# A change to a kernel

A Trainium2 kernel in raw Bass. Each change is traced through the code before it is run; then its result is given, and at the end why.

## The inputs

The reference program's inputs, by name, type and shape:

~~~text
x: float32 [3125, 128]
src: int32 [103125]
dst: int32 [103125]
edge_attr_32: float32 [103125, 32]
edge_attr_64: float32 [103125, 64]
edge_weight: float32 [103125]
L0_gnn_weight: float32 [128, 128]
L0_gnn_bias: float32 [128]
L1_gnn_rad_w0: float32 [64, 256]
L1_gnn_rad_b0: float32 [256]
L1_gnn_rad_w1: float32 [256, 128]
L1_gnn_rad_b1: float32 [128]
L1_gnn_sph_w0: float32 [32, 256]
L1_gnn_sph_b0: float32 [256]
L1_gnn_sph_w1: float32 [256, 128]
L1_gnn_sph_b1: float32 [128]
L1_gnn_wq: float32 [128, 128]
L1_gnn_wk: float32 [128, 128]
L1_gnn_wv: float32 [128, 128]
~~~

## The kernel

This version passes the check below. Parts that the changes do not touch are left out, as marked.

~~~python
from contextlib import ExitStack
import concourse.bass as bass
from concourse import mybir
P = 128
WIN = 64
TILES = 4
GE = P * TILES
HEADS, HD = 8, 16
RAD, SPH, HID = 64, 32, 256
EPS = 1e-5
AVG_NEIGHBORS = 16.0
UNROLL = 4
FIRST, LAST = 3, 2
CHUNK = 4
F32 = mybir.dt.float32
F32R = mybir.dt.float32r
BF16 = mybir.dt.bfloat16
I32 = mybir.dt.int32
ALU = mybir.AluOpType
ACT = mybir.ActivationFunctionType
AX = mybir.AxisListType
class Step:
    def __init__(self, c, unroll=1, i=0, p=0, total=0):
        self.c, self.unroll, self.i, self.p, self.total = c, unroll, i, p, total
    @property
    def n(self):
        return self.i * self.unroll + self.c
    @property
    def tick(self):
        return self.p * self.total + self.n
    def before(self, k):
        return isinstance(self.n, int) and self.n < k
    def is_last(self, k=1):
        return isinstance(self.n, int) and self.n >= self.total - k
    def slot(self, k):
        return self.c % k
    def round(self, k):
        per_pass = (self.total - self.slot(k) + k - 1) // k
        return self.p * per_pass + self.i * (self.unroll // k) + self.c // k
    def __add__(self, d):
        return Step(self.c + d, self.unroll, self.i, self.p, self.total)
    def __sub__(self, d):
        return self + (-d)
class MlpSemaphores:
    def __init__(self, sem, sems, w):
        self.s_x = sems(f"s_x_{w}_", 2)
        self.s_hi = sem(f"s_hi_{w}")
        self.s_lo = sem(f"s_lo_{w}")
        self.s_l1 = sem(f"s_l1_{w}")
        self.s_silu = sem(f"s_silu_{w}")
        self.s_w = sem(f"s_w_{w}")
def run_steps(eng, total, step, p=0):
    turns = (total - FIRST - LAST) // UNROLL
    assert FIRST + turns * UNROLL + LAST == total and turns > 0
    for c in range(FIRST):
        step(Step(c, p=p, total=total))
    with eng.Fori(0, turns) as i:
        for j in range(UNROLL):
            step(Step(FIRST + j, UNROLL, i, p, total))
    for c in range(total - LAST, total):
        step(Step(c, p=p, total=total))
def at(eng, value):
    return value if isinstance(value, int) else eng.snap(value)
def ds(start, size):
    return bass.DynSlice(start, size)
def build(nc, x, x_pad, src_idx, src_e, dst_e, dst_row, dst_first, cut_e, rad_t, sph_t, w_l0, b_l0, rad_w0, rad_b0,
          rad_w1, rad_b1, sph_w0, sph_b0, sph_w1, sph_b1, wq, wk, wv, out):
    N, D = x.shape
    NB = x_pad.shape[1]
    NP = NB * P
    G = dst_row.shape[0]
    COLS = G * TILES
    WINDOWS = NP // WIN
    PAIRS = G // 2
    DEG_COLS = 18
    DEG_STEPS = -(-COLS // DEG_COLS)
    DEG_STEPS += (FIRST + LAST - DEG_STEPS) % UNROLL
    CHUNKS = -(-NB // CHUNK)
    XS_DVE = 0, NB * 3 // 10, NB * 6 // 10
    XS_ACT = NB * 6 // 10, NB * 8 // 10, NB
    HI = NP // WIN
    with ExitStack() as ctx:
        def sb(name, shape, dt=F32):
            return ctx.enter_context(nc.sbuf_tensor(name, shape, dt))
        def sem(name):
            return ctx.enter_context(nc.semaphore(name))
        def sems(name, k):
            return [sem(f"{name}{i}") for i in range(k)]
        first_d = nc.dram_tensor("first_d", (1, PAIRS), F32).ap()
        relrow_d = nc.dram_tensor("relrow_d", (G, GE), BF16).ap()
        xs_d = nc.dram_tensor("xs_d", (NP, D), F32).ap()
        kv_d = nc.dram_tensor("kv_d", (NP, 2 * D), F32).ap()
        w_d = nc.dram_tensor("w_d", (PAIRS * P, TILES * D), F32).ap()
        q_d = nc.dram_tensor("q_d", (3, NP + WIN, D), BF16).ap()
# ... lines 95 to 99 left out
        onehot_t = sb("onehot_t", [P, 2, GE], BF16)
        relrow_sb = sb("relrow_sb", [P, 4, GE], BF16)
        qwin = sb("qwin", [P, 2, 2, D], BF16)
        xraw = sb("xraw", [RAD, 2, 2, GE])
        xsplit = sb("xsplit", [P, 2, 2, GE], F32R)
        hid = sb("hid", [P, 2, 4, GE])
        prod = sb("prod", [P, 2, TILES * D])
        w_sb = sb("w_sb", [P, 2, TILES * D])
        msg = sb("msg", [P, 2, TILES, D])
        red = sb("red", [P, 2, TILES, HEADS])
        alpha = sb("alpha", [P, 2, TILES, HEADS])
        rel0 = sb("rel0", [P, COLS])
        rel = sb("rel", [P, COLS])
        cut = sb("cut", [P, COLS])
        relrow0 = sb("relrow0", [PAIRS, 2, GE])
        relrow = sb("relrow", [PAIRS, 2, GE], BF16)
        base_f = sb("base_f", [P, PAIRS])
        base_i = sb("base_i", [1, PAIRS], I32)
        off = sb("off", [P, 1])
        passes_i = sb("passes_i", [1, 1], I32)
        iota_win = sb("iota_win", [P, WIN])
        iota_part = sb("iota_part", [P, 1])
        ident = sb("ident", [P, P])
# ... lines 123 to 131 left out
        w0_hi = sb("w0_hi", [P, 2, HID], F32R)
        w0_lo = sb("w0_lo", [P, 2, HID], F32R)
# ... lines 134 to 154 left out
        dst_f = sb("dst_f", [P, COLS])
        xs_sb = gath[:, :, :].rearrange("p a b -> p (a b)")[:, 0:NB * D].rearrange("p (b f) -> p b f", b=NB)
        x_raw = hid[:, :, :, :].rearrange("p a b c -> p (a b c)")[:, 0:NB * D].rearrange("p (b f) -> p b f", b=NB)
        kv_out = gath[:, :, :].rearrange("p c (b f) -> p c b f", b=CHUNK)
        def blocks(c):
            return range(CHUNK * c, min(NB, CHUNK * (c + 1)))
        bank = [ctx.enter_context(nc.psum_tensor(f"bank{i}", [P, 512], F32)) for i in range(8)]
        hid_ps = bank[0:4]
        w_ps = bank[4]
        q_ps = bank[5:7]
        sum_ps = bank[7]
        sum1_ps = bank[5:7]
        s_dst = sem("s_dst")
        s_src = sem("s_src")
        s_wts = sem("s_wts")
        s_const = sem("s_const")
        s_first = sem("s_first")
        s_firstb = sem("s_firstb")
        s_pre = sem("s_pre")
        s_set = sem("s_set")
        s_viol = sem("s_viol")
        s_hot = sem("s_hot")
# ... lines 177 to 184 left out
        s_hot1 = sem("s_hot1")
# ... lines 186 to 198 left out
        s_trc = sem("s_trc")
# ... lines 200 to 206 left out
        s_projc = sem("s_projc")
# ... lines 208 to 212 left out
        s_idx2 = sems("s_idx2_", 4)
        s_gath2 = sems("s_gath2_", 4)
        s_rr = sems("s_rr", 2)
        s_qw = sems("s_qw", 2)
        mlp1, mlp2 = MlpSemaphores(sem, sems, 1), MlpSemaphores(sem, sems, 2)
# ... lines 218 to 227 left out
        s_sum2 = sem("s_sum2")
# ... lines 229 to 239 left out
        WEIGHTS = 16 * 19
        def chunks_in(slot, k):
            return len(range(slot, CHUNKS, k))
        block = ctx.enter_context(nc.Block())
        def passes(eng):
            return eng.value_load(passes_i[0:1, 0:1], min_val=1, max_val=WINDOWS)
        @block.sync
        def _(sp):
# ... lines 248 to 261 left out
            for j, b in enumerate((rad_b0, sph_b0)):
                sp.dma_start(b0[:, 2 * j:2 * j + 2], b.rearrange("(c p) -> p c", p=P),
                             allow_slow_non_contiguous=True).then_inc(s_wts, 16)
            for j, w in enumerate((rad_w1, sph_w1)):
                sp.dma_start(w1[:, 2 * j:2 * j + 2, :], w.rearrange("(c p) f -> p c f", p=P)).then_inc(s_wts, 16)
# ... lines 267 to 283 left out
            n_pass = passes(sp)
            def load_features(s, mlp, odd):
                edge = at(sp, (s.n * 2 + odd) * GE)
                if not s.before(2):
                    sp.wait_ge(mlp.s_lo, (s - 2).tick + 1)
                sp.dma_start(xraw[:, s.slot(2), 0, :], rad_t[:, ds(edge, GE)]).then_inc(mlp.s_x[s.slot(2)], 16)
                for j in range(2):
                    sp.dma_start(xraw[j * SPH:(j + 1) * SPH, s.slot(2), 1, :],
                                 sph_t[:, ds(edge, GE)]).then_inc(mlp.s_x[s.slot(2)], 16)
            def load_idx(s, s_idx, s_gath):
                first = at(sp, s.n * 2)
                if not s.before(4):
                    for j in range(2):
                        sp.wait_ge(s_gath[2 * s.slot(2) + j], ((s - 4).round(2) + 1) * 16 * TILES)
                sp.dma_start(idx[:, s.slot(4), :].rearrange("p (j t) -> p j t", j=2),
                             src_idx[:, ds(first, 2), :]).then_inc(s_idx[s.slot(4)], 16)
            def store_weights(s):
                row = at(sp, s.n * P)
                sp.wait_ge(s_wcopy, s.tick + 1)
                sp.dma_start(w_d[ds(row, P), :],
                             w_sb[:, s.slot(2), :]).then_inc(s_wstore[s.slot(2)], 16)
            def sweep1(s):
                load_idx(s, s_idx1, s_gath1)
                load_features(s, mlp1, 0)
                if not s.before(3):
                    store_weights(s - 3)
                if s.is_last():
                    store_weights(s - 2)
                    store_weights(s - 1)
                    store_weights(s)
# ... lines 314 to 320 left out
            for c in range(CHUNKS):
                n, rows = len(blocks(c)), slice(blocks(c)[0] * P, (blocks(c)[-1] + 1) * P)
                sp.wait_ge(s_projc, blocks(c)[-1] // 2 + 1)
                sp.dma_start(kv_d[rows, :].rearrange("(b p) f -> p b f", p=P),
                             kv_out[:, c % 4, 0:n, :]).then_inc(s_kvt[c % 4], 16)
                sp.wait_ge(s_lo, c + 1)
                for part in range(3):
# ... lines 328 to 330 left out
                    if c == 1:
                        sp.dma_start(q_d[part, NP:NP + WIN, :],
                                     q_parts[0:WIN, 1, part, 0:D]).then_inc(s_qt[1], 16)
            def sweep2(s):
                a, h = s.slot(2), slice(2 * s.slot(2), 2 * s.slot(2) + 2)
                load_idx(s, s_idx2, s_gath2)
                if s.before(1):
                    load_features(s, mlp2, 1)
                    load_features(s + 1, mlp2, 1)
                elif not s.before(2):
                    load_features(s, mlp2, 1)
                if s.before(1):
                    sp.wait_ge(s_pass2, s.p * 4 + 2)
                    sp.dma_start(relrow_d.rearrange("(p j) e -> p j e", j=2), relrow[:, :, :]).then_inc(s_relrow, 16)
                    sp.wait_ge(s_relrow, s.p * 16 + 16)
                row, first = at(sp, s.n * P), at(sp, s.n * 2)
                if not s.before(2):
                    sp.wait_ge(s_hott, (s - 2).tick * 2 + 2)
                sp.dma_start(relrow_sb[:, h, :],
                             relrow_d[ds(first, 2), :].partition_broadcast(P)).then_inc(s_rr[a], 16)
                base = sp.value_load(base_i[0:1, ds(s.n, 1)], min_val=0, max_val=NP - 1)
                if not s.before(2):
                    sp.wait_ge(s_q, (s - 2).tick * 2 + 2)
                if s.before(1):
                    for j in range(4):
                        sp.wait_ge(s_qt[j], 48 * (chunks_in(j, 4) + (j == 1)))
                for part, to in enumerate((qwin[0:WIN, a, 0, :], qwin[WIN:2 * WIN, a, 0, :], qwin[0:WIN, a, 1, :])):
                    sp.dma_start(to, q_d[part, ds(base, WIN), :]).then_inc(s_qw[a], 16)
                if not s.before(2):
                    sp.wait_ge(s_qkw, (s - 2).tick * 2 + 1)
                sp.dma_start(w_sb[:, a, :],
                             w_d[ds(row, P), :]).then_inc(s_wload[a], 16)
            with sp.Fori(0, n_pass) as p:
                run_steps(sp, PAIRS, sweep2, p)
                sp.wait_ge(s_acc2, p * PAIRS + PAIRS)
                sp.sem_inc(s_sp_pass, 1)
            for c in range(CHUNKS):
                sp.wait_ge(s_fnorm, blocks(c)[-1] + 1)
                full = [b for b in blocks(c) if (b + 1) * P <= N]
                if full:
                    sp.dma_start(out[full[0] * P:(full[-1] + 1) * P, :].rearrange("(b p) f -> p b f", p=P),
                                 nodes[:, full[0]:full[-1] + 1, :]).then_inc(s_out, 16)
            if N % P:
# ... lines 374 to 376 left out
        def _(pool):
            pool.iota(iota_tmp[:, :, :], [[1, WIN], [0, DEG_COLS]], base=0, channel_multiplier=0,
                      allow_small_or_imprecise_dtypes=True).then_inc(s_const, 1)
            pool.memset(dig[:, :, COLS:DEG_STEPS * DEG_COLS], 255.0).then_inc(s_const, 1)
            pool.iota(iota_win[:, :], [[1, WIN]], base=0, channel_multiplier=0,
                      allow_small_or_imprecise_dtypes=True).then_inc(s_const, 1)
            pool.wait_ge(s_const, 3)
            for j in range(P // WIN):
                pool.iota(iota_part[j * WIN:(j + 1) * WIN, :], [[0, 1]], base=0, channel_multiplier=1,
                          allow_small_or_imprecise_dtypes=True).then_inc(s_const, 1)
            pool.wait_ge(s_const, 5)
            pool.memset(ones[:, :], 1.0).then_inc(s_const, 1)
# ... lines 389 to 394 left out
            done = [0]
            def step(ins):
                done[0] += 1
                ins.then_inc(s_set, 1)
                return done[0]
            def step_wait(v):
                pool.wait_ge(s_set, v)
# ... lines 402 to 440 left out
            pool.wait_ge(s_xs, 64)
            def gather(s, s_idx, s_gath, used, table, width):
                pool.wait_ge(s_idx[s.slot(4)], s.round(4) * 16 + 16)
                for j in range(2):
                    k = 2 * s.slot(2) + j
                    if not s.before(2):
                        pool.wait_ge(*used(s - 2, j))
                    pool.sem_inc(s_go, 1)
                    for t in range(TILES):
                        pool.indirect_dma_start(gath[:, k, t * width:(t + 1) * width], None, table,
                                                bass.IndirectOffsetOnAxis(ap=idx[:, s.slot(4), j * TILES + t:j * TILES + t + 1], axis=0)
                                                ).then_inc(s_gath[k], 16)
            def used1(s, j):
                return s_sum1, s.tick + 1
            def used2(s, j):
                return s_msg, s.tick * 2 + j + 1
            with pool.Fori(0, n_pass) as p:
                run_steps(pool, PAIRS, lambda s: gather(s, s_idx1, s_gath1, used1, xs_d, D), p)
                pool.wait_ge(s_acc1, p * PAIRS + PAIRS)
            pool.wait_ge(s_conv, CHUNKS)
            pool.memset(acc[:, :], 0.0).then_inc(s_clear, 1)
            for j in range(4):
                pool.wait_ge(s_kvt[j], 16 * chunks_in(j, 4))
            with pool.Fori(0, n_pass) as p:
                run_steps(pool, PAIRS, lambda s: gather(s, s_idx2, s_gath2, used2, kv_d, 2 * D), p)
                pool.wait_ge(s_acc2, p * PAIRS + PAIRS)
        @block.scalar
        def _(act):
            act.wait_ge(s_pre, PRE.deg)
            act.activation(dinv[:, :], dinv[:, :], ACT.Sqrt).then_inc(s_degp, 1)
            act.wait_ge(s_wts, WEIGHTS)
            act.wait_ge(s_pre, PRE.dinv)
            for b in range(XS_ACT[0], NB):
                act.activation(xs_sb[:, b, :], x_raw[:, b, :], ACT.Copy, scale=dinv[:, b:b + 1]).then_inc(s_xsa, 1)
            act.wait_ge(s_set, SET.all)
            act.wait_ge(s_xsa, NB - XS_ACT[0])
            act.wait_ge(s_pre, PRE.passes)
            n_pass = passes(act)
            def split_hi(s, mlp):
                act.wait_ge(mlp.s_x[s.slot(2)], (s.round(2) + 1) * 48)
                if not s.before(2):
                    act.wait_ge(mlp.s_l1, ((s - 2).tick + 1) * 4)
                act.activation(xsplit[0:RAD, s.slot(2), :, :], xraw[:, s.slot(2), :, :], ACT.Copy).then_inc(mlp.s_hi, 1)
            def silu(s, mlp):
                for c in range(4):
                    act.wait_ge(mlp.s_l1, s.tick * 4 + c + 1)
                    if c == 0 and not s.before(2):
                        act.wait_ge(mlp.s_w, (s - 2).tick + 1)
                    act.activation(hid[:, s.slot(2), c, :], hid_ps[c][:, :], ACT.Silu,
                                   bias=b0[:, c:c + 1]).then_inc(mlp.s_silu, 1)
            def activate(s, mlp):
                if s.before(1):
                    split_hi(s, mlp)
                    split_hi(s + 1, mlp)
                    silu(s, mlp)
                if not s.is_last(2):
                    split_hi(s + 2, mlp)
                if not s.is_last():
                    silu(s + 1, mlp)
            def sweep1(s):
                activate(s, mlp1)
                act.wait_ge(mlp1.s_w, s.tick + 1)
                if not s.before(2):
                    act.wait_ge(s_wstore[s.slot(2)], ((s - 2).round(2) + 1) * 16)
                act.activation(w_sb[:, s.slot(2), :], w_ps[:, :], ACT.Copy).then_inc(s_wcopy, 1)
            with act.Fori(0, n_pass) as p:
                run_steps(act, PAIRS, sweep1, p)
                for j in range(2):
                    act.wait_ge(s_wstore[j], (p + 1) * 16 * ((PAIRS + 1 - j) // 2))
                act.wait_ge(s_acc1, p * PAIRS + PAIRS)
            def root(c, s_var, s_std):
                act.wait_ge(s_var, c + 1)
                r = rstd[:, blocks(c)[0]:blocks(c)[-1] + 1]
                act.activation(r, r, ACT.Sqrt).then_inc(s_std, 1)
            def scaled(c, s_shift, s_norm):
                act.wait_ge(s_shift, c + 1)
                for b in blocks(c):
                    act.activation(nodes[:, b, :], nodes[:, b, :], ACT.Identity, bias=shift[:, b:b + 1],
                                   scale=rstd[:, b:b + 1]).then_inc(s_norm, 1)
            def copy_transposes(c):
                act.wait_ge(s_tr, c + 1)
                if c >= 2:
                    act.wait_ge(s_proj, blocks(c - 2)[-1] + 1)
                cols = slice(0, len(blocks(c)) * P)
                act.activation(x_t[:, c % 2, cols], bank[2 + c % 2][:, cols], ACT.Copy).then_inc(s_trc, 1)
            def q_hi(c):
                cols = slice(0, len(blocks(c)) * D)
                act.wait_ge(s_projq, c + 1)
                if c >= 4:
                    act.wait_ge(s_qt[c % 4], 48 * (c // 4) + (48 if c % 4 == 1 else 0))
                act.activation(q_parts[:, c % 4, 0, cols], bank[4 + c % 2][:, cols], ACT.Copy).then_inc(s_hi, 1)
            def q_mid(c):
                cols = slice(0, len(blocks(c)) * D)
                act.wait_ge(s_rest, c + 1)
                act.activation(q_parts[:, c % 4, 1, cols], q_rest[:, cols], ACT.Copy).then_inc(s_mid, 1)
            def copy_kv(c):
                if c >= 4:
                    act.wait_ge(s_kvt[c % 4], c // 4 * 16)
                for b in blocks(c)[::2]:
                    n = min(2, NB - b)
                    act.wait_ge(s_proj, b + n)
                    act.activation(kv_out[:, c % 4, b % CHUNK:b % CHUNK + n, :].rearrange("p b f -> p (b f)"),
                                   bank[6 + b // 2 % 2][:, 0:n * 2 * D], ACT.Copy).then_inc(s_projc, 1)
            root(0, s_var, s_std)
            root(1, s_var, s_std)
            scaled(0, s_shift, s_norm)
            for c in range(CHUNKS + 1):
                if c < CHUNKS:
                    copy_transposes(c)
                if c >= 1:
                    q_hi(c - 1)
                if c + 1 < CHUNKS:
                    scaled(c + 1, s_shift, s_norm)
                if c >= 1:
                    copy_kv(c - 1)
                    q_mid(c - 1)
                if c + 2 < CHUNKS:
                    root(c + 2, s_var, s_std)
            with act.Fori(0, n_pass) as p:
                run_steps(act, PAIRS, lambda s: activate(s, mlp2), p)
                act.wait_ge(s_acc2, p * PAIRS + PAIRS)
            root(0, s_fvar, s_fstd)
            root(1, s_fvar, s_fstd)
            for c in range(CHUNKS):
                scaled(c, s_fshift, s_fnorm)
                if c + 2 < CHUNKS:
                    root(c + 2, s_fvar, s_fstd)
        @block.tensor
        def _(pe):
            def count(s):
                b = s.slot(4)
                pe.wait_ge(s_hot, s.n + 1)
                for t in range(DEG_COLS):
                    one = isinstance(s.n, int)
                    mm = pe.matmul(bank[1][0:WIN, 0:HI], lo_hot[:, b, :, t], hi_hot[:, b, :, t],
                                   start=(one and s.n == 0 and t == 0),
                                   stop=(one and s.n == DEG_STEPS - 1 and t == DEG_COLS - 1),
                                   skip_group_check=True)
                mm.then_inc(s_degmm, 1)
            run_steps(pe, DEG_STEPS, count)
            pe.wait_ge(s_const, 9)
            pe.wait_ge(s_pre, PRE.viol)
            pe.matmul(bank[0][:, 0:1], ones[:, :], small[:, 2:3], start=True, stop=True).then_inc(s_viol, 1)
            pe.wait_ge(s_pre, PRE.passes)
            n_pass = passes(pe)
            pe.wait_ge(s_wts, WEIGHTS)
            pe.wait_ge(s_set, SET.all)
            pe.wait_ge(s_b1, 16)
            def layer1(s, mlp):
                b = s.slot(2)
                pe.wait_ge(mlp.s_lo, s.tick + 1)
                for c in range(4):
                    if not s.before(1):
                        pe.wait_ge(mlp.s_silu, (s - 1).tick * 4 + c + 1)
                    m, cols = c // 2, slice((c % 2) * P, (c % 2) * P + P)
                    mm = pe.matmul(hid_ps[c][:, :], w0_hi[:, m, cols], xsplit[:, b, m, :], start=True, stop=(m == 1))
                    if m == 0:
                        mm = pe.matmul(hid_ps[c][:, :], w0_lo[:, m, cols], xsplit[:, b, m, :], start=False, stop=True)
                    mm.then_inc(mlp.s_l1, 1)
            def layer2(s, mlp, s_read, per_step):
                b = s.slot(2)
                if not s.before(1):
                    pe.wait_ge(s_read, s.tick * per_step)
                pe.matmul(w_ps[:, :], ones_bf[:, :], b1_bf[:, :], start=True, stop=False, skip_group_check=True)
                for c in range(4):
                    pe.wait_ge(mlp.s_silu, s.tick * 4 + c + 1)
                    for t in range(TILES):
                        mm = pe.matmul(w_ps[:, t * D:(t + 1) * D], hid[:, b, c, t * P:(t + 1) * P], w1[:, c, :],
                                       start=False, stop=(c == 3), skip_group_check=True)
                mm.then_inc(mlp.s_w, 1)
            def sum1(s):
                b = s.slot(2)
                pe.wait_ge(s_hot1, s.tick + 1)
                if not s.before(2):
                    pe.wait_ge(s_acc1, (s - 2).tick + 1)
                for j in range(2):
                    k = 2 * b + j
                    pe.wait_ge(s_gath1[k], (s.round(2) + 1) * 16 * TILES)
                    for t in range(TILES):
                        mm = pe.matmul(sum1_ps[b][:, 0:WIN], gath[:, k, t * D:(t + 1) * D],
                                       onehot[:, b, j * TILES + t, :], start=(j == 0 and t == 0),
                                       stop=(j == 1 and t == TILES - 1))
                mm.then_inc(s_sum1, 1)
            def sweep1(s):
                if s.before(1):
                    layer1(s, mlp1)
                if not s.is_last():
                    layer1(s + 1, mlp1)
                layer2(s, mlp1, s_wcopy, 1)
                sum1(s)
            with pe.Fori(0, n_pass) as p:
                run_steps(pe, PAIRS, sweep1, p)
                pe.wait_ge(s_acc1, p * PAIRS + PAIRS)
                pe.wait_ge(s_wcopy, p * PAIRS + PAIRS)
            def convolve(c):
                if c >= 2:
                    pe.wait_ge(s_row, blocks(c - 2)[-1] + 1)
                for b in blocks(c):
                    at = b % CHUNK * D
                    mm = pe.matmul(bank[c % 2][:, at:at + D], acc[:, b * P:(b + 1) * P], w_l0_sb[:, :],
                                   start=True, stop=True, skip_group_check=True)
                mm.then_inc(s_conv, 1)
            def transpose(c):
                if c >= 2:
                    pe.wait_ge(s_trc, c - 1)
                for b in blocks(c):
                    pe.wait_ge(s_norm, b + 1)
                    at = b % CHUNK * P
                    mm = pe.transpose(bank[2 + c % 2][:, at:at + P], nodes[:, b, :], ident[:, :])
                mm.then_inc(s_tr, 1)
            def project(c):
                pe.wait_ge(s_trc, c + 1)
                if c >= 2:
                    pe.wait_ge(s_rest, c - 1)
                for b in blocks(c):
                    at = b % CHUNK * P
                    mm = pe.matmul(bank[4 + c % 2][:, at:at + D], x_t[:, c % 2, at:at + P], wqkv[:, 0:D],
                                   start=True, stop=True, skip_group_check=True)
                mm.then_inc(s_projq, 1)
                for b in blocks(c):
                    if b >= 4 and b % 2 == 0:
                        pe.wait_ge(s_projc, b // 2 - 1)
                    at, to = b % CHUNK * P, b % 2 * 2 * D
                    pe.matmul(bank[6 + b // 2 % 2][:, to:to + 2 * D], x_t[:, c % 2, at:at + P], wqkv[:, D:3 * D],
                              start=True, stop=True, skip_group_check=True).then_inc(s_proj, 1)
            convolve(0)
            convolve(1)
# ... lines 668 to 673 left out
            project(CHUNKS - 1)
            pe.wait_ge(s_projc, (NB + 1) // 2)
            def expand_q(s, j):
                pe.wait_ge(s_hott, s.tick * 2 + j + 1)
                if j == 0:
                    pe.wait_ge(s_qw[s.slot(2)], (s.round(2) + 1) * 48)
                if not s.before(1):
                    pe.wait_ge(s_qk, (s - 1).tick * 2 + j + 1)
                for t in range(TILES):
                    to, edges = q_ps[j][:, t * D:(t + 1) * D], slice(t * P, (t + 1) * P)
                    pe.matmul(to, onehot_t[:, j, edges], qwin[:, s.slot(2), 0, :], start=True, stop=False,
                              skip_group_check=True)
                    mm = pe.matmul(to, onehot_t[0:WIN, j, edges], qwin[0:WIN, s.slot(2), 1, :], start=False, stop=True,
                                   skip_group_check=True)
                mm.then_inc(s_q, 1)
            def sum2(s, j):
                pe.wait_ge(s_msg, s.tick * 2 + j + 1)
                if j == 0 and not s.before(1):
                    pe.wait_ge(s_acc2, s.tick)
                for t in range(TILES):
                    mm = pe.matmul(sum_ps[:, 0:WIN], msg[:, j, t, :], onehot[:, s.slot(2), j * TILES + t, :],
                                   start=(j == 0 and t == 0), stop=(j == 1 and t == TILES - 1),
                                   skip_group_check=True)
                mm.then_inc(s_sum2, 1)
            def sweep2(s):
                if s.before(1):
                    layer1(s, mlp2)
                    expand_q(s, 0)
                    expand_q(s, 1)
                if not s.is_last():
                    layer1(s + 1, mlp2)
                if not s.before(1):
                    sum2(s - 1, 1)
                layer2(s, mlp2, s_qkw, 2)
                if not s.is_last():
                    expand_q(s + 1, 0)
                sum2(s, 0)
                if not s.is_last():
                    expand_q(s + 1, 1)
                else:
                    sum2(s, 1)
            with pe.Fori(0, n_pass) as p:
                run_steps(pe, PAIRS, sweep2, p)
                pe.wait_ge(s_acc2, p * PAIRS + PAIRS)
            for c in range(CHUNKS):
                if c >= 2:
                    pe.wait_ge(s_frow, c - 1)
                for b in blocks(c):
                    at = b % CHUNK * P
                    mm = pe.transpose(bank[c % 2][:, at:at + P], acc[:, b * P:(b + 1) * P], ident[:, :])
                mm.then_inc(s_ftr, 1)
        @block.vector
        def _(dve):
            done = [0]
            def pre(ins):
                done[0] += 1
                ins.then_inc(s_pre, 1)
                return done[0]
            def pre_wait(v):
                dve.wait_ge(s_pre, v)
            def pair_bcast(row):
                return row.unsqueeze(2).to_broadcast([P, PAIRS, 2 * TILES])
            def by_pair(t):
                return t.rearrange("p (g t) -> p g t", t=2 * TILES)
# ... lines 738 to 745 left out
            def hots(s):
                b = s.slot(4)
                if not s.before(4):
                    dve.wait_ge(s_degmm, (s - 4).n + 1)
                for j, (hot, w) in enumerate(((lo_hot, WIN), (hi_hot, HI))):
                    digits = dig[:, j, ds(s.n * DEG_COLS, DEG_COLS)].unsqueeze(1).to_broadcast([P, w, DEG_COLS])
                    last = dve.tensor_tensor(hot[:, b, :, :], digits, iota_dig[:, 0:w, :], ALU.is_equal)
                last.then_inc(s_hot, 1)
# ... lines 754 to 800 left out
            def start_pass(p, s_pass, rows):
                steps = 4 if rows else 3
                if rows:
                    dve.tensor_scalar(relrow[:, :, :], relrow0[:, :, :], off[0:PAIRS, 0:1], None,
                                      ALU.subtract).then_inc(s_pass, 1)
                dve.tensor_scalar(base_i[:, :], base_f[0:1, :], off[0:1, 0:1], None, ALU.add).then_inc(s_pass, 1)
                dve.tensor_scalar(rel[:, :], rel0[:, :], off[:, 0:1], None, ALU.subtract).then_inc(s_pass, 1)
                dve.wait_ge(s_pass, p * steps + steps - 1)
                dve.tensor_scalar(off[:, :], off[:, :], float(WIN), None, ALU.add).then_inc(s_pass, 1)
                dve.wait_ge(s_pass, p * steps + steps)
            def one_hot(s):
                at = rel[:, ds(s.n * 2 * TILES, 2 * TILES)].unsqueeze(2).to_broadcast([P, 2 * TILES, WIN])
                nodes_in = iota_win[:, :].unsqueeze(1).to_broadcast([P, 2 * TILES, WIN])
                return dve.tensor_tensor(onehot[:, s.slot(2), :, :], at, nodes_in, ALU.is_equal)
            def split_lo(s, mlp):
                dve.wait_ge(mlp.s_hi, s.tick + 1)
                dve.tensor_tensor(xsplit[RAD:P, s.slot(2), :, :], xraw[:, s.slot(2), :, :],
                                  xsplit[0:RAD, s.slot(2), :, :].bitcast(F32), ALU.subtract).then_inc(mlp.s_lo, 1)
            bases = [None] * UNROLL
            def load_base(s):
                if isinstance(s.n, int):
                    bases[0] = dve.value_load(base_i[0:1, s.n - 1:s.n], min_val=0, max_val=NP - 1)
                elif s.c == FIRST:
                    _, bases[:] = nc.values_load_multi_w_load_instructions(
                        base_i[0:1, ds(s.n - 1, UNROLL)], engines=[mybir.EngineType.DVE], min_val=0, max_val=NP - 1,
                        skip_runtime_bounds_check_because="base_i holds node numbers")
                else:
                    bases.append(bases.pop(0))
            def add_window(s, ps, value, s_sum, s_acc):
                dve.wait_ge(s_sum, value)
                if not s.before(1):
                    dve.wait_ge(s_acc, s.tick)
                here = acc[:, ds(bases[0], WIN)]
                dve.tensor_tensor(here, here, ps[:, 0:WIN], ALU.add).then_inc(s_acc, 1)
            def sweep1(s):
                if not s.before(1):
                    load_base(s)
                if s.before(1):
                    one_hot(s).then_inc(s_hot1, 1)
                    split_lo(s, mlp1)
                    split_lo(s + 1, mlp1)
                if not s.is_last():
                    if not s.before(1):
                        dve.wait_ge(s_sum1, s.tick)
                    one_hot(s + 1).then_inc(s_hot1, 1)
                if not s.before(1):
                    add_window(s - 1, sum1_ps[(s - 1).slot(2)], s.tick, s_sum1, s_acc1)
                if not s.is_last(2):
                    split_lo(s + 2, mlp1)
                if s.is_last():
                    load_base(s + 1)
                    add_window(s, sum1_ps[s.slot(2)], s.tick + 1, s_sum1, s_acc1)
            with dve.Fori(0, n_pass) as p:
                start_pass(p, s_pass1, False)
                run_steps(dve, PAIRS, sweep1, p)
                dve.wait_ge(s_acc1, p * PAIRS + PAIRS)
            def statistics(c, row, s_row, rows_done, s_bn, s_mv):
                own = blocks(c)
                for b in range(own[0], own[-1] + 3):
                    if b in own:
                        row(b)
                    if b - 1 in own:
                        dve.wait_ge(s_row, rows_done(b - 1))
                        dve.bn_stats(stats[:, b - 1, :], nodes[:, b - 1, :]).then_inc(s_bn, 1)
                    if b - 2 in own:
                        dve.wait_ge(s_bn, b - 1)
                        dve.bn_aggr(meanvar[:, b - 2, :], stats[:, b - 2, :]).then_inc(s_mv, 1)
            def variance(c, s_mv, s_var):
                own = slice(blocks(c)[0], blocks(c)[-1] + 1)
                dve.wait_ge(s_mv, own.stop)
                dve.tensor_scalar(rstd[:, own], meanvar[:, own, 1], EPS, None, ALU.add).then_inc(s_var, 1)
            def inverse(c, s_std, s_inv):
                own = slice(blocks(c)[0], blocks(c)[-1] + 1)
                dve.wait_ge(s_std, c + 1)
                dve.reciprocal(rstd[:, own], rstd[:, own]).then_inc(s_inv, 1)
            def layer0_row(b):
                if b % CHUNK == 0:
                    dve.wait_ge(s_conv, b // CHUNK + 1)
                at = b % CHUNK * D
                dve.scalar_tensor_tensor(out=nodes[:, b, :], in0=bank[b // CHUNK % 2][:, at:at + D],
                                         scalar=dinv[:, b:b + 1], in1=nodes[:, b, :],
                                         op0=ALU.mult, op1=ALU.add).then_inc(s_row, 1)
            def scale_and_shift(c, s_std, s_inv, s_shift):
                own = slice(blocks(c)[0], blocks(c)[-1] + 1)
                inverse(c, s_std, s_inv)
                dve.wait_ge(s_inv, c + 1)
                dve.scalar_tensor_tensor(out=shift[:, own], in0=meanvar[:, own, 0], scalar=-1.0, in1=rstd[:, own],
                                         op0=ALU.mult, op1=ALU.mult).then_inc(s_shift, 1)
            def split_q(c):
                cols = slice(0, len(blocks(c)) * D)
                dve.wait_ge(s_hi, c + 1)
                if c >= 1:
                    dve.wait_ge(s_lo, c)
                dve.tensor_tensor(q_rest[:, cols], bank[4 + c % 2][:, cols], q_parts[:, c % 4, 0, cols],
                                  ALU.subtract).then_inc(s_rest, 1)
                dve.wait_ge(s_mid, c + 1)
                dve.tensor_tensor(q_parts[:, c % 4, 2, cols], q_rest[:, cols], q_parts[:, c % 4, 1, cols],
                                  ALU.subtract).then_inc(s_lo, 1)
            for c in range(2):
                statistics(c, layer0_row, s_row, lambda b: b + 1, s_bn, s_mv)
                variance(c, s_mv, s_var)
            scale_and_shift(0, s_std, s_inv, s_shift)
            for c in range(CHUNKS + 1):
                if c + 1 < CHUNKS:
                    scale_and_shift(c + 1, s_std, s_inv, s_shift)
                if c + 2 < CHUNKS:
                    statistics(c + 2, layer0_row, s_row, lambda b: b + 1, s_bn, s_mv)
                    variance(c + 2, s_mv, s_var)
                if c >= 1:
                    split_q(c - 1)
            v_off = pre(dve.memset(off[:, :], 0.0))
            def one_hot_t(s, j):
                dve.wait_ge(s_rr[s.slot(2)], (s.round(2) + 1) * 16)
                if not s.before(1):
                    dve.wait_ge(s_q, (s - 1).tick * 2 + j + 1)
                dve.tensor_scalar(onehot_t[:, j, :], relrow_sb[:, 2 * s.slot(2) + j, :], iota_part[:, :], None,
                                  ALU.is_equal).then_inc(s_hott, 1)
            def sweep2(s):
                kv = [gath[:, 2 * s.slot(2) + j, :].rearrange("p (t c f) -> p t c f", t=TILES, c=2) for j in range(2)]
                def times_k(j):
                    dve.wait_ge(s_gath2[2 * s.slot(2) + j], (s.round(2) + 1) * 16 * TILES)
                    dve.wait_ge(s_q, s.tick * 2 + j + 1)
                    dve.tensor_tensor(prod[:, j, :].rearrange("p (t f) -> p t f", t=TILES), kv[j][:, :, 0, :],
                                      q_ps[j][:, :].rearrange("p (t f) -> p t f", t=TILES), ALU.mult).then_inc(s_qk, 1)
                def times_w(j):
                    dve.wait_ge(s_qk, s.tick * 2 + j + 1)
                    if j == 0:
                        dve.wait_ge(s_wload[s.slot(2)], (s.round(2) + 1) * 16)
                        w = w_sb[:, s.slot(2), :]
                    else:
                        dve.wait_ge(mlp2.s_w, s.tick + 1)
                        w = w_ps[:, :]
                    dve.tensor_tensor(prod[:, j, :], prod[:, j, :], w, ALU.mult).then_inc(s_qkw, 1)
                def head_sums(j):
                    dve.wait_ge(s_qkw, s.tick * 2 + j + 1)
                    dve.tensor_reduce(red[:, j, :, :].rearrange("p t h -> p (t h)"),
                                      prod[:, j, :].rearrange("p (h d) -> p h d", d=HD), AX.X, ALU.add).then_inc(s_red, 1)
                def times_cutoff(j):
                    weight = cut[:, ds(s.n * 2 * TILES + j * TILES, TILES)].unsqueeze(2).to_broadcast([P, TILES, HEADS])
                    dve.wait_ge(s_red, s.tick * 2 + j + 1)
                    dve.tensor_tensor(alpha[:, j, :, :], red[:, j, :, :], weight, ALU.mult).then_inc(s_al, 1)
                def message(j):
                    a = alpha[:, j, :, :].unsqueeze(3).to_broadcast([P, TILES, HEADS, HD])
                    dve.wait_ge(s_al, s.tick * 2 + j + 1)
                    dve.tensor_tensor(msg[:, j, :, :].rearrange("p t (h d) -> p t h d", d=HD),
                                      kv[j][:, :, 1, :].rearrange("p t (h d) -> p t h d", d=HD), a,
                                      ALU.mult).then_inc(s_msg, 1)
                if s.before(1):
                    split_lo(s, mlp2)
                    split_lo(s + 1, mlp2)
                    one_hot(s)
                    one_hot_t(s, 0)
                    one_hot_t(s, 1)
                else:
                    load_base(s)
                times_k(0)
                times_k(1)
                times_w(0)
                if not s.before(1):
                    add_window(s - 1, sum_ps, s.tick * 2, s_sum2, s_acc2)
                head_sums(0)
                if not s.is_last():
                    one_hot_t(s + 1, 0)
                times_cutoff(0)
                if not s.is_last():
                    one_hot_t(s + 1, 1)
                message(0)
                if not s.is_last(2):
                    split_lo(s + 2, mlp2)
                times_w(1)
                if not s.is_last():
                    one_hot(s + 1)
                head_sums(1)
                times_cutoff(1)
                message(1)
                if s.is_last():
                    load_base(s + 1)
                    add_window(s, sum_ps, s.tick * 2 + 2, s_sum2, s_acc2)
            pre_wait(v_off)
            dve.wait_ge(s_clear, 1)
            with dve.Fori(0, n_pass) as p:
                start_pass(p, s_pass2, True)
                run_steps(dve, PAIRS, sweep2, p)
                dve.wait_ge(s_acc2, p * PAIRS + PAIRS)
            def layer1_row(b):
                if b % CHUNK == 0:
                    c = b // CHUNK
                    rows = nodes[:, b:blocks(c)[-1] + 1, :].rearrange("p b f -> p (b f)")
                    dve.wait_ge(s_ftr, c + 1)
                    dve.tensor_tensor(rows, rows, bank[c % 2][:, 0:len(blocks(c)) * D], ALU.add).then_inc(s_frow, 1)
            for c in range(CHUNKS):
                statistics(c, layer1_row, s_frow, lambda b: b // CHUNK + 1, s_fbn, s_fmv)
                variance(c, s_fmv, s_fvar)
                if c >= 1:
# ... lines 995 to 1007 left out
def _pad(a, n, fill):
    import numpy as np
    out = np.full((n,) + a.shape[1:], fill, a.dtype)
    out[:a.shape[0]] = a
    return out
def kernel(**inputs):
# ... lines 1014 to 1023 left out
    def columns(v):
        return np.ascontiguousarray(v.reshape(-1, P).T)
# ... lines 1026 to 1043 left out
    args = {k: nc.dram_tensor(f"in_{k}", v.shape, mybir.dt.from_np(v.dtype), kind="ExternalInput").ap()
            for k, v in arrays.items()}
    args["out"] = nc.dram_tensor("out_0", a["x"].shape, F32, kind="ExternalOutput").ap()
# ... lines 1047 to 1050 left out
~~~

## The check

Each version is built for the chip and then run in the instruction-level simulator with its race detector on. The run must end, and the outputs must be finite and agree with the reference within bounds. A version can fail by a data race, a semaphore race, a deadlock, NaN or inf, wrong values, a read of memory that it has not written, or a refusal by the build. The simulator fills memory that was never written with NaN and refuses most reads of bytes that still belong to an earlier tile.

## Change 1, to the kernel above

~~~diff
--- before.py
+++ after.py
@@ -106,8 +106,6 @@
         prod = sb("prod", [P, 2, TILES * D])
         w_sb = sb("w_sb", [P, 2, TILES * D])
         msg = sb("msg", [P, 2, TILES, D])
-        red = sb("red", [P, 2, TILES, HEADS])
-        alpha = sb("alpha", [P, 2, TILES, HEADS])
         rel0 = sb("rel0", [P, COLS])
         rel = sb("rel", [P, COLS])
         cut = sb("cut", [P, COLS])
@@ -164,6 +162,11 @@
         q_ps = bank[5:7]
         sum_ps = bank[7]
         sum1_ps = bank[5:7]
+        def heads_ps(at):
+            return bank[7][:, at:at + 2 * TILES * HEADS].rearrange("p (j t h) -> p j t h", j=2, t=TILES)
+        red = heads_ps(128)
+        alpha = heads_ps(192)
+        iota_ps = bank[7][:, 256:256 + WIN]
         s_dst = sem("s_dst")
         s_src = sem("s_src")
         s_wts = sem("s_wts")
@@ -808,9 +811,9 @@
                 dve.wait_ge(s_pass, p * steps + steps - 1)
                 dve.tensor_scalar(off[:, :], off[:, :], float(WIN), None, ALU.add).then_inc(s_pass, 1)
                 dve.wait_ge(s_pass, p * steps + steps)
-            def one_hot(s):
+            def one_hot(s, iota):
                 at = rel[:, ds(s.n * 2 * TILES, 2 * TILES)].unsqueeze(2).to_broadcast([P, 2 * TILES, WIN])
-                nodes_in = iota_win[:, :].unsqueeze(1).to_broadcast([P, 2 * TILES, WIN])
+                nodes_in = iota.unsqueeze(1).to_broadcast([P, 2 * TILES, WIN])
                 return dve.tensor_tensor(onehot[:, s.slot(2), :, :], at, nodes_in, ALU.is_equal)
             def split_lo(s, mlp):
                 dve.wait_ge(mlp.s_hi, s.tick + 1)
@@ -836,13 +839,13 @@
                 if not s.before(1):
                     load_base(s)
                 if s.before(1):
-                    one_hot(s).then_inc(s_hot1, 1)
+                    one_hot(s, iota_win[:, :]).then_inc(s_hot1, 1)
                     split_lo(s, mlp1)
                     split_lo(s + 1, mlp1)
                 if not s.is_last():
                     if not s.before(1):
                         dve.wait_ge(s_sum1, s.tick)
-                    one_hot(s + 1).then_inc(s_hot1, 1)
+                    one_hot(s + 1, iota_win[:, :]).then_inc(s_hot1, 1)
                 if not s.before(1):
                     add_window(s - 1, sum1_ps[(s - 1).slot(2)], s.tick, s_sum1, s_acc1)
                 if not s.is_last(2):
@@ -908,6 +911,8 @@
                     variance(c + 2, s_mv, s_var)
                 if c >= 1:
                     split_q(c - 1)
+            dve.wait_ge(s_projc, (NB + 1) // 2)
+            pre(dve.tensor_copy(iota_ps, iota_win[:, :]))
             v_off = pre(dve.memset(off[:, :], 0.0))
             def one_hot_t(s, j):
                 dve.wait_ge(s_rr[s.slot(2)], (s.round(2) + 1) * 16)
@@ -948,7 +953,7 @@
                 if s.before(1):
                     split_lo(s, mlp2)
                     split_lo(s + 1, mlp2)
-                    one_hot(s)
+                    one_hot(s, iota_ps)
                     one_hot_t(s, 0)
                     one_hot_t(s, 1)
                 else:
@@ -969,7 +974,7 @@
                     split_lo(s + 2, mlp2)
                 times_w(1)
                 if not s.is_last():
-                    one_hot(s + 1)
+                    one_hot(s + 1, iota_ps)
                 head_sums(1)
                 times_cutoff(1)
                 message(1)
~~~

### Trace

1. The diff, hunk by hunk.
- SBUF tensors `red` and `alpha` are removed.
- `heads_ps(at)` is added. `red` becomes bank 7 columns 128:192, `alpha` columns 192:256 and `iota_ps` columns 256:320. `sum_ps` stays bank 7, used at columns 0:64.
- `one_hot` takes an `iota` operand.
- sweep1 passes `iota_win[:, :]`.
- Before the `off` memset, DVE gains `dve.wait_ge(s_projc, (NB + 1) // 2)` and `pre(dve.tensor_copy(iota_ps, iota_win[:, :]))`.
- sweep2's two `one_hot` calls read `iota_ps`.

2. Shapes. 2 * TILES * HEADS = 2*4*8 = 64 columns, so each of `red` and `alpha` is [P, 2, 4, 8]. In bytes of the 2048-byte bank, the sums hold 0:256, `red` 512:768, `alpha` 768:1024 and the iota 1024:1280. There is no overlap and everything fits. `red[:, j, :, :]` flattens to 32 columns, matching `prod` viewed as 512/16 = 32 heads. This closes.

3. Are the operands legal for VectorE? `head_sums` reads SBUF and writes fp32 PSUM. `times_cutoff` reads `red` (PSUM) and `cut` (SBUF). `message` reads `gath` (SBUF) and `alpha` (PSUM) and writes SBUF. `one_hot` reads `rel` (SBUF) and the iota (PSUM). Each has at most one PSUM tensor input, and every PSUM write is fp32. GpSimd and DMA touch none of the moved names: Pool still handles `gath`, and `sp` never names `red` or `alpha`. This closes.

4. Can the new `s_projc` wait hang? ACT increments it once per pair of blocks in `copy_kv`. `project(CHUNKS - 1)` is followed on PE by the same wait, `pe.wait_ge(s_projc, (NB + 1) // 2)`, so that total is reached. DVE arrives after `split_q(CHUNKS - 1)`, which waited for `s_mid` of the last chunk. ACT issues `q_mid(c - 1)` after `copy_kv(c - 1)`, and `copy_kv` waits on PE and the kv stores, not on anything DVE does later. No cycle arises.

5. Does the iota copy hit bank 7 while projection uses it? The projection's kv blocks use `bank[6 + b // 2 % 2]`, so bank 7 is used for odd pairs. The wait needs every ACT copy complete, and each copy waited on `s_proj` of its blocks. The next PE use of bank 7 is `sum2(0, 0)`, which waits for `s_msg` >= 1. DVE raises that only after `pre_wait(v_off)`. The copy is clear on both sides.

6. Is the iota written before `one_hot(s, iota_ps)` reads it? `pre` counts the copy, then the memset, so `v_off` is one larger than before. `pre_wait(v_off)` needs both increments. Earlier `PRE` values are reached before these two, and waits on them are `>=`. The definition of `PRE` is left out, but the added increment comes after those counts. This closes.

7. Does `start=True` in `sum2` erase the iota or the heads? The Trainium skill's PSUM page states that a first matmul clears only the written bits of the bank, never the data, and that bytes it does not write remain readable by VectorE. The matmuls write columns 0:64 only. Values therefore survive, apart from timing.

8. Same-engine chains. `times_cutoff(j)` waits for `s_red` and `message(j)` for `s_al`, so read-after-write on the moved buffers stays guarded. Reuse of `red[:, j]` in the next step follows `s_al` and `s_msg` progress. `message(1)` of step s waited for `s_al` >= 2s+2; `add_window` at s+1 waits for `s_sum2` >= 2s+2, which needed `s_msg` >= 2s+2. This closes.

9. Is each PE write to bank 7 kept apart from DVE's new accesses? There are two kinds, starting with `sum2(s - 1, 1)`. Take s = 1. PE waits for `s_msg` >= 2, so step 0's DVE accesses to bank 7 are complete. In step 1 DVE runs `times_k(0)`, `times_k(1)` and `times_w(0)`, which touch banks 5 and 6 and SBUF. Then `add_window(0, sum_ps, 2, s_sum2, s_acc2)` waits for `s_sum2` >= 2, which is this matmul group. Only afterwards comes `head_sums(0)`. This half is ordered.

10. The other kind is `sum2(s, 0)`. Take s = 0. PE waits `pe.wait_ge(s_msg, s.tick * 2 + j + 1)`, value 1, then issues 4 matmuls into bank 7 and raises `s_sum2` to 1. `message(0)` raises `s_msg` to 1, and DVE goes on:
- `split_lo(2, mlp2)` waits for `s_hi` >= 3.
- `times_w(1)` waits for `s_qk` >= 2 and `mlp2.s_w` >= 1.
- `one_hot(1, iota_ps)` has no wait and reads bank 7.
- `head_sums(1)` waits for `s_qkw` >= 2 and writes bank 7.
- `times_cutoff(1)` reads and writes bank 7, and `message(1)` reads it.

11. Does any of those waits imply that `sum2(0, 0)` finished? `mlp2.s_w` = 1 comes from `layer2(0)`, and PE order is `layer2(s)`, `expand_q(s + 1, 0)`, `sum2(s, 0)`, so it is earlier. `s_hi` = 3 comes from `split_hi(2)`, which waits for `s_l1` >= 4, that is `layer1(0)`, earlier still. `s_qk`, `s_qkw`, `s_red` and `s_al` are DVE's own. The first DVE wait on `s_sum2` after this is in step 1, with value 2, after all four accesses.

12. A middle step, s = 5: PE starts `sum2(5, 0)` at `s_msg` >= 11 and `s_acc2` >= 5. DVE passed `message(0)` for 11, then reads the iota and writes `red[:, 1]` with `s_sum2` >= 10 as its last known value. At the last step `one_hot` is absent, but `head_sums(1)`, `times_cutoff(1)` and `message(1)` remain unordered against `sum2(s, 0)`; `add_window` comes only after them. The gap exists in every step of every pass.

13. Are disjoint columns enough? The PSUM page says they are not: TensorE writing and VectorE reading or writing one bank and quadrant collide even on disjoint columns. `sum2` writes all 128 partitions and the DVE operands span all 128. Before the change, DVE's only sweep2 access to bank 7 was `add_window`, fenced by `s_sum2` before and `s_acc2` after. That fence does not cover the moved buffers.

14. Weighing. Shapes, operands, initial writes and the new wait all close. No byte is shared, so values would likely come out right if the bank accesses happened to miss each other; `split_lo` and `times_w(1)` do give the matmuls some time, but time is not an order. The unordered pair is `sum2(s, 0)` on PE against `one_hot(s + 1, iota_ps)` and `head_sums(1)` on DVE, first in step 0. The forecast is a PSUM bank conflict reported as a race; the remaining doubt is whether the detector judges this pair by order or by actual overlap.

Verdict before the run: it fails with a data race (chance of passing: 17 in 100).

### Result

The version failed with a data race.

~~~text
PsumBankConflict: PSUM bank conflict (core 0): DVE READ(bank7) and the earlier PE WRITE(bank7) both use PSUM bank 7, partitions 0-31, and nothing orders them: the earlier instruction is PE instruction #4099 and engine DVE is only synchronized with PE instructions through #4087.
Prior Instruction I-3797 :  PE Matmult out=[dt.float32@bank7_set:[[512, 128], [1, 64]]] in=[dt.float32@onehot_set+192:[[1024, 128], [1, 64]], dt.float32@msg_set+384:[[1024, 128], [1, 128]]] start_tensor_calc=False stop_tensor_calc=False tile_size=(128, 128) tile_position=(0, 0)  update:S[s_sum2]++1
Current Instruction I-5273 : DVE TensorTensor out=[dt.float32@onehot_set+512:[[1024, 128], [1, 512]]] in=[dt.float32@rel_set+8:[[808, 128], [1, 8], [0, 64]], dt.float32@bank7_set+256:[[512, 128], [0, 8], [1, 64]]] op=AluOpType.is_equal 
~~~

## Trying a fix

Steps 10 to 13 found it: PE #4099 is the last matmul of `sum2(0, 0)`, and I-5273 is `one_hot(1, iota_ps)`, with DVE synchronized only through #4087. One wait on `s_sum2` after `times_w(1)` must order all four later accesses, also in the last step.

~~~diff
--- before.py
+++ after.py
@@ -974,4 +974,5 @@
                     split_lo(s + 2, mlp2)
                 times_w(1)
+                dve.wait_ge(s_sum2, s.tick * 2 + 1)
                 if not s.is_last():
                     one_hot(s + 1, iota_ps)
~~~

`sum2(s, 0)` raises `s_sum2` to 2 * tick + 1, so the iota read and the second half's accesses follow it. The next increment needs `message(1)`, after the wait. The new risk is a cycle, but PE reaches `sum2(s, 0)` on `s_msg`, `s_acc2`, `s_hott`, `s_qk`, `s_qkw` and `s_lo` counts that DVE raises earlier. The bank's written bits, cleared by `start=True` beside live columns, leave some doubt; a pass is likely. Chance of passing: 88 in 100.

The patched version passed the check.

The pass confirms that one wait on `s_sum2` orders the bank 7 accesses after it, in middle and last steps too, and that it closes no cycle; the patched version was not run on a chip. It cures the fault and keeps the whole change. It gives up the overlap of `sum2(s, 0)` with the next `one_hot` and the j=1 head work. A wait before `times_w(1)` would also order them, but would hold back a bank 4 read.

## Why change 1 failed

The deciding rule comes from the message and the PSUM page: different engines on one bank and quadrant must be ordered, even at disjoint columns. Before the change these lines needed no such order, because `red`, `alpha` and `iota_win` lay in SBUF. That page measures wrong reads and dropped writes on trn2, so an overlap would harm a chip.

The trace in hindsight. The forecast was right. Steps 10 and 11 decided it by showing that no DVE wait in between covers the pair; step 13 supplied the bank rule. Step 6 leans on the left-out definition of `PRE`, though the failure does not depend on it. The doubt in step 14, order or actual overlap, is settled for this pair: the message objects that "nothing orders them". The gaps that step 12 finds in middle and last steps were not reached in the failing version; the patched version ran those steps only with the wait in place.

To carry over. When scratch or constants of VectorE or ScalarE move into a PSUM bank that another engine uses, check each access against each access of the other engine to the same bank and 32-partition quadrant for a semaphore order, since disjoint columns do not separate them.
